# A change to a kernel

A Trainium2 kernel in Tile. Each change is traced through the code before it is run; then its result is given, and at the end why.

## The inputs

The reference program's inputs, by name, type and shape:

~~~text
x: float32 [4096, 512]
adj: int32 [4096, 4096]
L0_gnn_WQ: float32 [512, 512]
L0_gnn_WK: float32 [512, 512]
L0_gnn_WV: float32 [512, 512]
L0_gnn_we: float32 [1, 64]
L0_gnn_be: float32 [1]
L1_gnn_W_self: float32 [512, 512]
L1_gnn_b_self: float32 [512]
L1_gnn_W_nb: float32 [512, 512]
L1_gnn_b_nb: float32 [512]
L1_gnn_W_comb: float32 [1024, 512]
L1_gnn_b_comb: float32 [512]
~~~

## The kernel

This version passes the check below. Parts that the changes do not touch are left out, as marked.

~~~python
from contextlib import ExitStack
import concourse.bass as bass
import concourse.tile as tile
from concourse import mybir
from concourse.bass import ds, ts
from concourse.masks import make_identity
from concourse._compat import with_exitstack
F32 = mybir.dt.float32
BF16 = mybir.dt.bfloat16
I32 = mybir.dt.int32
AF = mybir.ActivationFunctionType
ALU = mybir.AluOpType
# ... lines 13 to 15 left out
P = 128
D = 512
# ... lines 18 to 25 left out
    st = pool.tile([P, n, 6], F32, tag="ln_st", name="ln_st")
# ... lines 27 to 69 left out
):
    nc = tc.nc
    N = x.shape[0]
    KT = N // P
# ... lines 74 to 82 left out
    dram = ctx.enter_context(tc.tile_pool(name="dram", bufs=1, space=DRAM))
# ... lines 84 to 94 left out
    with ExitStack() as l0:
# ... lines 96 to 99 left out
        with ExitStack() as pa:
# ... lines 101 to 113 left out
            for name, w in (("wq", wqT), ("wk", wkT), ("wv", wvT)):
                t = wp.tile([P, NC, D], F32, tag=name, name=name)
                nc.sync.dma_start(t, w.rearrange("(c p) f -> p c f", p=P))
                ws.append(t)
# ... lines 118 to 142 left out
                        pm = psm.tile([P, TB * P], F32, tag="pm", name="pm")
# ... lines 144 to 167 left out
                    pm = psm.tile([P, H, HD], F32, tag="pm", name="pv")
# ... lines 169 to 196 left out
        with ExitStack() as pb:
            bp = pb.enter_context(tc.tile_pool(name="b", bufs=2))
# ... lines 199 to 202 left out
            def load_tile(g, qt):
                qT = bp.tile([P, 2, P], F32, tag="qT", name="qT")
                nc.sync.dma_start(qT, qT_d[g, qt])
                xg = bp.tile([P, 2 * P], F32, tag="xg", name="xg")
                nc.sync.dma_start(xg, x[ts(qt, P), ts(g, 2 * P)])
# ... lines 208 to 214 left out
                return qT, xg, am
# ... lines 216 to 283 left out
            def values(u, k, hT):
# ... lines 285 to 297 left out
                if gi == NG - 1:
# ... lines 299 to 304 left out
                    if pr == 1 and s == 1:
                        xo = bp.tile([P, 2 * P], F32, tag="xo", name="xo")
                        nc.vector.scalar_tensor_tensor(
                            xo, u["o"], 1.0 / H, u["xg"], ALU.mult, ALU.add
                        )
                        nc.gpsimd.dma_start(x1_d[ts(qt, P), ts(g, 2 * P)], xo)
# ... lines 311 to 314 left out
            for ti in range(len(tiles) + 1):
                for pr in range(2):
                    u = None
                    if ti < len(tiles):
                        g, qt = tiles[ti]
                        if pr == 0:
                            qT, xg, am = loaded
# ... lines 322 to 324 left out
                        u = {
                            "at": (g, qt, pr), "qT": qT, "xg": xg, "am": am, "o": o,
# ... lines 327 to 364 left out
    with ExitStack() as l1:
# ... lines 366 to 372 left out
        with ExitStack() as pf:
# ... lines 374 to 380 left out
            with tc.tile_pool(name="foldtmp", bufs=1) as ft:
# ... lines 382 to 392 left out
                        pm = psm.tile([P, D], F32, tag="pm", name="pmw")
# ... lines 394 to 399 left out
                    pm = psm.tile([P, D], F32, tag="pm", name="pmb")
# ... lines 401 to 416 left out
                pg = psm.tile([P, D], F32, tag="pm", name="pg")
                pr_ = psm.tile([P, D], F32, tag="pm", name="pr")
# ... lines 419 to 425 left out
        with ExitStack() as pc:
            cp = pc.enter_context(tc.tile_pool(name="c", bufs=3))
# ... lines 428 to 465 left out
FIRST = 4
GMAX = 10
DENSE = 8
MAGIC = 0x5F3759DF
def stats_of(nc, pool, x, mv):
    st = pool.tile([P, 6], F32, tag="st_s", name="st_s")
# ... lines 472 to 483 left out
):
    nc = tc.nc
    N = x.shape[0]
    KT = N // P
    TB = 2
    NB = KT // TB
    dram = ctx.enter_context(tc.tile_pool(name="sdram", bufs=1, space=DRAM))
# ... lines 491 to 493 left out
    X1_d = dram.tile([N, 2, D], F32, tag="X1_d", name="X1_d")
    cp = ctx.enter_context(tc.tile_pool(name="sconst", bufs=1))
# ... lines 496 to 533 left out
        for at in (HALF_R - N, HALF_R - N // 2, END_R)
# ... lines 535 to 554 left out
    with ExitStack() as pa:
# ... lines 556 to 565 left out
        st = [dict() for _ in range(KT)]
# ... lines 567 to 570 left out
        def load_adj(t):
            halves = []
            for j in range(2):
# ... lines 574 to 579 left out
                halves.append(at)
# ... lines 581 to 654 left out
        def masks(t, j):
# ... lines 656 to 660 left out
            st[t].setdefault("mk", []).append(mk)
# ... lines 662 to 677 left out
        def stats(t):
# ... lines 679 to 721 left out
            pv = ps.tile([P, D], F32, tag="pm", name="pv")
# ... lines 723 to 726 left out
                vs = pool.tile([P, D], F32, tag="gs", name="vs")
# ... lines 728 to 814 left out
        for t in range(XB):
            stats(t)
# ... lines 817 to 819 left out
        for t in range(XB, 2 * XB - 1):
            stats(t)
# ... lines 822 to 826 left out
        for t in range(KT):
# ... lines 828 to 853 left out
            on(stats, t + 2 * XB - 1)
# ... lines 855 to 877 left out
        def more_values(n):
            for t in late_v[:n]:
                at = END_R + len(written) % 4 * D
                written.append(
# ... lines 882 to 900 left out
        pts = [psm.tile([P, HF], F32, tag="pm", name="r_pt") for k in range(2)]
# ... lines 902 to 904 left out
        pps = [psm.tile([P, HF], F32, tag="pm", name="r_pp") for k in range(2)]
# ... lines 906 to 947 left out
        pp = psm.tile([P, 2, KT], F32, tag="pm", name="r_pm")
# ... lines 949 to 960 left out
    with ExitStack() as pb:
        gp = pb.enter_context(tc.tile_pool(name="sg", bufs=4))
        bp = pb.enter_context(tc.tile_pool(name="sb", bufs=2))
        xp = pb.enter_context(tc.tile_pool(name="sbx", bufs=8))
        psq = pb.enter_context(tc.tile_pool(name="spsq", bufs=2, space=PSUM))
        pst = pb.enter_context(tc.tile_pool(name="spst2", bufs=2, space=PSUM))
        psm = pb.enter_context(tc.tile_pool(name="spsm2", bufs=3, space=PSUM))
        psk = pb.enter_context(tc.tile_pool(name="spsk", bufs=1, space=PSUM))
        pb.enter_context(tc.manual_schedule())
        def gather(dst, src, idx, at=0):
# ... lines 971 to 974 left out
            if at:
                beyond.append(last[0])
# ... lines 977 to 979 left out
        def put_rows(dst, r, src):
# ... lines 981 to 988 left out
            puts.append(new)
# ... lines 990 to 1000 left out
        st = [dict() for _ in range(KT)]
        def rows(r):
# ... lines 1003 to 1008 left out
            else:
                km = xp.tile([P, ROWX], F32, tag="km", name="km", bufs=8)
                gather(km, K_d[:, :], perm[:, r : r + 1], D)
            st[r].update(km=km, xg=km[:, M_X:ROWX])
        def query_norm(r):
# ... lines 1014 to 1017 left out
            nc.scalar.activation(
                s["hq"], s["xg"], AF.Relu, bias=smeta[:, r, M_LN + 1 - M_DEG : M_LN + 2 - M_DEG],
# ... lines 1020 to 1031 left out
        def key_gathers(r):
# ... lines 1033 to 1035 left out
            for g0 in range(1, S, GRP):
                g = min(GRP, S - g0)
                if r in fused:
# ... lines 1039 to 1041 left out
                    for i in range(g):
                        todo.append((kv[:, i, :], K_d[:, :], sidx[:, r, g0 + i : g0 + i + 1]))
                    tiles.append((kv[:, :, D:], g0, g))
                    continue
                kg = gp.tile([P, GRP, D], F32, tag="kg", name="kg")
                for i in range(g):
                    todo.append((kg[:, i, :], K_d[:, :], sidx[:, r, g0 + i : g0 + i + 1], D))
                tiles.append((kg[:, :g, :], g0, g))
            st[r]["kg"] = tiles
            return todo
        def value_gathers(r):
            s = st[r]
            s["o"] = xp.tile([P, D], F32, tag="o", name="o", bufs=3)
            return [(s["o"][:, ts(h, HD)], V_h, s["vi"][:, h : h + 1]) for h in range(H)]
        V_h = K_d.rearrange("n (a d) -> (n a) d", d=HD)
        def own_values(r):
            s = st[r]
            s["o"] = xp.tile([P, D], F32, tag="o", name="o", bufs=3)
            if r in wide:
                nc.scalar.copy(s["o"], s["own"][:, 0:D])
            else:
                gather(s["o"], K_d[:, :], perm[:, r : r + 1])
        def scores(r, within):
            s = st[r]
            sc = bp.tile([P, LIST, H], F32, tag="sc", name="sc", bufs=1)
            for kk, g0, g in s["kg"]:
                pr = bp.tile([P, GRP, D], F32, tag="pr", name="pr", bufs=1)
                nc.vector.tensor_tensor(
                    pr[:, :g, :], s["q"].unsqueeze(1).to_broadcast([P, g, D]), kk, ALU.mult
                )
                nc.vector.tensor_reduce(
                    sc[:, g0 : g0 + g, :],
                    pr[:, :g, :].rearrange("p g (h d) -> p g h d", h=H), AX.X, ALU.add,
                )
                if g0:
                    within()
                    within = lambda: None
            s["sc"] = sc
        def winners(r):
            s = st[r]
            S = CAPS[r]
            sc = s["sc"]
            idf = s["km"][:, D : D + LIST]
            pen = s["km"][:, D + M_PEN : D + M_PEN + LIST]
            nc.vector.tensor_tensor(
                sc[:, :S, :], sc[:, :S, :], pen[:, :S].unsqueeze(2).to_broadcast([P, S, H]),
                ALU.add,
            )
            m = bp.tile([P, H], F32, tag="m", name="m")
            nc.vector.tensor_reduce(
                m, sc[:, :S, :].rearrange("p s h -> p h s"), AX.X, ALU.max
            )
            mb = m.unsqueeze(1).to_broadcast([P, S, H])
            if r in fused:
                best = psk.tile([P, LISTV, H], F32, tag="best", name="best")[:, :S, :]
                nc.vector.scalar_tensor_tensor(
                    best, sc[:, :S, :], -TIE, mb, ALU.add, ALU.is_ge,
                    accum_out=cnts[:, r : r + 1],
                )
                for k in range(1, S):
                    nc.vector.copy_predicated(
                        s["o"].rearrange("p (h d) -> p h d", h=H),
                        best[:, k, :].bitcast(I32).unsqueeze(2).to_broadcast([P, H, HD]),
                        big[:, ds(others(r) + (k - 1) * 2 * D, D)].rearrange(
                            "p (h d) -> p h d", h=H
                        ),
                    )
                return
            nc.vector.scalar_tensor_tensor(
                sc[:, :S, :], sc[:, :S, :], -TIE, mb, ALU.add, ALU.is_ge,
                accum_out=cnts[:, r : r + 1],
            )
            nc.vector.tensor_tensor(
                sc[:, :S, :], sc[:, :S, :], idf[:, :S].unsqueeze(2).to_broadcast([P, S, H]),
                ALU.mult,
            )
            win = bp.tile([P, H], F32, tag="win", name="win")
            nc.vector.tensor_reduce(
                win, sc[:, :S, :].rearrange("p s h -> p h s"), AX.X, ALU.add
            )
            nc.vector.tensor_scalar(win, win, float(N - 1), float(VKX // HD), ALU.min, ALU.mult)
# ... lines 1123 to 1133 stand in the diff
                nc.scalar.activation(junk, xo, AF.Copy, scale=-1.0 / D, accum_out=q[:, 0:1])
                nc.scalar.activation(junk, xo, AF.Square, bias=q[:, 0:1], accum_out=q[:, 1:2])
                nc.scalar.activation(q[:, 2:3], q[:, 1:2], AF.Sqrt, bias=epsb, scale=1.0 / D)
                nc.scalar.activation(q[:, 3:4], q[:, 1:2], AF.Identity, bias=epsh, scale=-0.5 / D)
                s.update(xo=xo, sq=q, hn=junk)
                return
            mv = bp.tile([P, 2], F32, tag="mv1", name="mv1")
            stats_of(nc, bp, xo, mv)
            v = bp.tile([P, 1], F32, tag="v1", name="v1")
            nc.vector.tensor_scalar(v, mv[:, 1:2], EPS, None, ALU.add)
            rs = bp.tile([P, 1], F32, tag="rs1", name="rs1")
            nc.scalar.activation(rs, v, AF.Sqrt)
            s.update(xo=xo, mv=mv, v=v, rs=rs)
        def layer1_inverse(r):
            q = st[r]["sq"]
            nc.vector.reciprocal(q[:, 4:5], q[:, 2:3])
        def layer1_norm(r):
            s = st[r]
            if "sq" in s:
                xo, q = s["xo"], s["sq"]
                nc.scalar.activation(q[:, 5:6], q[:, 4:5], AF.Square)
                nc.scalar.activation(q[:, 5:6], q[:, 5:6], AF.Identity, bias=three, scale=q[:, 3:4])
                nc.scalar.activation(q[:, 6:7], q[:, 4:5], AF.Copy, scale=q[:, 5:6])
                nc.scalar.activation(q[:, 7:8], q[:, 6:7], AF.Copy, scale=q[:, 0:1])
                nc.scalar.activation(s["hn"], xo, AF.Relu, bias=q[:, 7:8], scale=q[:, 6:7])
                return
            xo, mv, v, rs = (s[k] for k in ("xo", "mv", "v", "rs"))
            nc.vector.reciprocal(rs, rs)
            newton(nc, bp, v, rs, 1, 1)
            nb = bp.tile([P, 1], F32, tag="nb1", name="nb1")
            nc.vector.scalar_tensor_tensor(nb, mv[:, 0:1], -1.0, rs, ALU.mult, ALU.mult)
            hn = bp.tile([P, D], F32, tag="hn1", name="hn1", bufs=3)
            nc.scalar.activation(hn, xo, AF.Relu, bias=nb, scale=rs)
            s["hn"] = hn
        def layer1_turn(r):
            st[r]["hnp"] = transposed(st[r]["hn"])
        def layer1_copy(r):
            s = st[r]
            s["hT1"] = bp.tile([P, NC, P], F32, tag="hT1", name="hT1")
            nc.scalar.copy(s["hT1"], s["hnp"])
        def layer1(r):
            s = st[r]
            s["pg"] = psm.tile([P, D], F32, tag="pm", name="pg")
            project(s["pg"], s["hT1"], wN)
            s["pr"] = own_product(s)
        def own_product(s):
            pr = psm.tile([P, D], F32, tag="pm", name="pr")
            nc.tensor.matmul(pr, ones[0:1, :], bb[0:1, :], start=True, stop=False)
            for c in range(NC):
                nc.tensor.matmul(pr, s["hT1"][:, c, :], wS[:, c, :], start=False, stop=(c == NC - 1))
            return pr
        def layer1_move(r):
            s = st[r]
            s["gs"] = bp.tile([P, D], F32, tag="gs", name="gs")
            nc.scalar.copy(s["gs"], s["pg"])
        def layer1_out(r):
            s = st[r]
            own = bp.tile([P, D], F32, tag="own", name="own")
            nc.vector.scalar_tensor_tensor(
                own, s["gs"], smeta[:, r, M_RD + 1 - M_DEG : M_RD + 2 - M_DEG], s["pr"],
# ... lines 1194 to 1202 stand in the diff
                for c in range(NC):
                    nc.vector.tensor_copy(
                        fb[:, ts(c, P)], bcs[k][:, c : c + 1].to_broadcast([P, P])
                    )
                fbs.append(fb)
        fbs = []
        biased = []
        def fold(k, i):
            pm = psm.tile([P, D], F32, tag="pm", name="pmw")
            if i < NC:
                left = F[:, ds(2 * k * NC, NC), ts(i, P)]
            else:
                left = fbs[k].rearrange("p (c q) -> p c q", q=P)
            project(pm, left, F[:, ds((2 * k + 1) * NC, NC), :])
            if i < NC:
                nc.scalar.copy((wS, wN)[k][:, i, :], pm)
            else:
                biased.append(pm)
        def fold_bias():
            for pm in biased:
                nc.vector.tensor_tensor(bb, pm, bb, ALU.add)
        between = {
            1: [(1, i) for i in range(NC)], 2: [(0, i) for i in range(NC)],
            3: [(1, NC), (0, NC)],
        }
        def dense_words():
            wg = gp.tile([P, DENSE, SEG], F32, tag="kg", name="wg")
            for r in range(DENSE):
                gather(wg[:, r, :], W_d[:, :], perm[:, r : r + 1])
            return wg
        def dense_turn(wg):
            wT = wp.tile([P, 2, DENSE, P], I32, tag="w_a", name="wT")
            for a in range(0, DENSE, 2):
                pt = pst.tile([P, NC, P], F32, tag="tr", name="tr")
                for h in range(2):
                    for b in range(2):
                        nc.tensor.transpose(pt[:, 2 * h + b, :], wg[:, a + b, ts(h, P)], ident)
                nc.vector.tensor_copy(
                    wT[:, :, a : a + 2, :], pt.rearrange("p (h b) q -> p h b q", h=2)
                )
            return wT
        fused, apart = list(range(VTILE, KT)), list(range(VTILE))
        turns = apart[:FIRST]
        left, last_tiles, m = apart[FIRST:], fused[-3:], KT - FIRST - 3
        n = m - len(left)
        for k in range(m):
            f = (k + 1) * n // m
            turns.append(fused[f - 1] if f > k * n // m else left.pop(0))
        turns += last_tiles
        pos = {r: p for p, r in enumerate(turns)}
        OWN0 = (LISTV - 1) * 2 * D
        OWNS = (KT * D - OWN0) // VKX
        wide = [r for r in fused if r not in last_tiles and pos[r] > 7]
        big = room
        def others(r):
            return (CAPS[KT - 5] - 1) * 2 * D if r >= KT - 4 and r % 2 == 0 else 0
        plan = {k: {} for k in ("value", "stats", "turn", "layer1", "move")}
        ready, tail = [], []
        for r in turns:
            p = pos[r]
            if r in fused:
                ready.append((p + 1, p, r))
            else:
                v = p + 3 if p + 2 > FIRST and turns[p + 2] in apart else p + 2
                plan["value"][r] = v
                ready.append((v + 1, p, r))
        i = 0
        while ready:
            ripe = sorted(e for e in ready if e[0] <= i)
            for e in ripe[: 2 if i >= KT - 4 else 1]:
                ready.remove(e)
                r = e[2]
                plan["stats"][r] = i
                plan["turn"][r] = t = i if i >= KT - 2 else i + 1
                if t + 1 < KT - 1:
                    plan["layer1"][r] = t + 1
                    plan["move"][r] = t + 2
                else:
                    tail.append(r)
            i += 1
        def on(step, i):
            if 0 <= i < KT:
                return step(turns[i])
            return []
        def late(step, kind, i, *args):
            out_ = []
            for r in turns:
                if plan[kind].get(r) == i:
                    out_ += step(r, *args) or []
            return out_
        def tail_turn(r):
            k = tail.index(r)
            at = HALF_R + TAIL0 + k * D
            st[r]["hT1"] = room[:, at : at + D].rearrange("p (c q) -> p c q", q=P)
            nc.scalar.copy(st[r]["hT1"], st[r]["hnp"])
        def tail_product(r):
            s = st[r]
            s["pg"] = psm.tile([P, D], F32, tag="pm", name="pg")
            project(s["pg"], s["hT1"], wN)
        def tail_move(r):
            s = st[r]
            s["gs"] = gsl[tail.index(r) // GRP][:, tail.index(r) % GRP]
# ... lines 1305 to 1310 stand in the diff
            if i == 0:
                load_bias()
            if i == 1:
                wS = wp.tile([P, NC, D], F32, tag="w_b", name="swS")
                wN = bp.tile([P, NC, D], F32, tag="swN", name="swN", bufs=1)
            a, b = on(key_gathers, i), late(value_gathers, "value", i)
            while a or b:
                for q, n in ((a, max(1, round(len(a) / max(1, len(b))))), (b, 1)):
                    for g in q[:n]:
                        gather(*g)
                    del q[:n]
            on(rows, i + 5)
            late(layer1_move, "move", i)
            on(query_copy, i + 2)
            late(layer1_copy, "layer1", i)
            early = [r for r in tail if plan["turn"][r] == i - 1]
            for r in early:
# ... lines 1328 to 1336 stand in the diff
                fold(*part)
            late(layer1, "layer1", i)
            for r in early:
                tail_product(r)
            if i in (-2, -1, 0):
                n = 2
                for t in late_v[:n]:
                    w = values_out(t, values(t, psm), bp, nc.sync)
                    for g in beyond:
                        tc.declare_no_dep(w.ins, g.ins, reason="other columns")
                    written.append(w)
                del late_v[:n]
# ... lines 1349 to 1380 stand in the diff
            e = r
            while e < KT and CAPS[e] == CAPS[r]:
                e += 1
            nc.vector.tensor_scalar(
                over[:, r:e], smeta[:, r:e, 0], float(CAPS[r] - 1), 256.0, ALU.is_gt, ALU.mult
            )
            r = e
        nc.vector.tensor_scalar(cnts, cnts, float(H), 256.0, ALU.not_equal, ALU.mult)
        nc.vector.tensor_tensor(over, over, cnts, ALU.max)
        nc.vector.tensor_tensor(over, over, flags, ALU.max)
        fm = bp.tile([P, 1], F32, tag="fm", name="fm", bufs=1)
        nc.vector.tensor_reduce(fm, over, AX.X, ALU.max)
        nc.vector.tensor_scalar(fm, fm, 256.0, None, ALU.is_ge)
        fps = psk.tile([P, LISTV, H], F32, tag="best", name="fps")[0:1, 0, 0:1]
        nc.tensor.matmul(fps, fm, ones[:, 0:1], start=True, stop=True)
        fi = cp.tile([1, 1], I32, tag="fi", name="fi")
        nc.vector.tensor_copy(fi, fps)
        wT = dense_turn(wg)
        for r in tail:
            s = st[r]
            s["pr"] = own_product(s)
            layer1_out(r)
    with ExitStack() as pd:
        dp = pd.enter_context(tc.tile_pool(name="sd", bufs=4))
        gp = pd.enter_context(tc.tile_pool(name="sdg", bufs=3))
        psd = pd.enter_context(tc.tile_pool(name="spsd", bufs=1, space=PSUM))
        order = pd.enter_context(ExitStack())
        order.enter_context(tc.manual_schedule())
        dacc = [psd.tile([P, D], F32, tag=f"da{r}", name="da") for r in range(DENSE)]
        masks, keys = {}, {}
        def dense_mask(s):
            mk = gp.tile([P, 2, DENSE, P], F32, tag="mk", name="mk")
            nc.vector.tensor_scalar(
                mk.rearrange("p h b q -> p (h b q)").bitcast(I32),
                wT.rearrange("p h b q -> p (h b q)"), 22 - s, 0x40000000,
                ALU.logical_shift_left, ALU.bitwise_and,
            )
            masks[s] = mk
        def dense_keys(s):
            gk = gp.tile([P, 2, D], F32, tag="gk", name="gk")
            nc.scalar.dma_start(
                gk, G_d[ds(s * SEG, SEG), :].rearrange("(h p) f -> p h f", p=P)
            )
            keys[s] = gk
        def dense_sum(s):
            todo = [(h, r) for h in range(2) for r in range(DENSE)]
            if s == NPL - 1:
                todo.sort(key=lambda hr: hr[1])
            for h, r in todo:
                nc.tensor.matmul(
                    dacc[r], masks[s][:, h, r, :], keys[s][:, h, :],
                    start=(s == 0 and h == 0), stop=(s == NPL - 1 and h == 1),
                )
        def load_x1(r):
            x1 = dp.tile([P, 2, D], F32, tag="x1", name="x1", bufs=DENSE + 5)
            nc.sync.dma_start(x1, X1_d[ts(r, P), :, :])
            return x1
        def finish(r, acc, by, x1):
            x1, y = x1[:, 0, :], x1[:, 1, :]
            nc.vector.scalar_tensor_tensor(y, acc, by, y, ALU.mult, ALU.add)
            nc.vector.scalar_tensor_tensor(y, y, 0.0, x1, ALU.max, ALU.add)
            done.append((r, y))
        def put():
            put_rows(out[:, :], *done.pop(0))
        def total(g, n):
            acc = dp.tile([P, D], F32, tag="acc", name="acc", bufs=2)
            nc.vector.tensor_reduce(
                acc, g[:, 0:n, :].rearrange("p n f -> p f n"), AX.X, ALU.add
            )
            return acc
        def halved(g, n):
            while n > 1:
                h = n // 2
                nc.vector.tensor_tensor(
                    g[:, 0:h, :], g[:, 0:h, :], g[:, n - h : n, :], ALU.add
                )
                n -= h
            return g[:, 0, :]
        half = cp.tile([P, DENSE], F32, tag="half", name="half")
        nc.vector.tensor_scalar(half, smeta[:, 0:DENSE, M_RD - M_DEG], 0.5, None, ALU.mult)
        done = []
        puts.clear()
        for s in range(NPL):
            dense_keys(s)
        ahead = 3
        for s in range(ahead):
            dense_mask(s)
            dense_sum(s)
        s = ahead
        calls = 0
        pace = 11
# ... lines 1472 to 1478 stand in the diff
            for i in range(n):
# ... lines 1480 to 1485 stand in the diff
            while s < NPL and calls >= pace * (s - 2):
                dense_mask(s)
                dense_sum(s)
# ... lines 1489 to 1495 stand in the diff
    return nc.values_load(fi[0:1, 0:1], min_val=0, max_val=P)
def kernel_body(tc, *args):
    left = sparse_path(tc, *args)
    with tc.If(left > 0):
        general_path(tc, *args)
def program(arrays):
    import concourse.bacc as _bacc
    nc = _bacc.Bacc("TRN2", target_bir_lowering=False, num_devices=1)
    args = [
        nc.dram_tensor(n, a.shape, mybir.dt.from_np(a.dtype), kind="ExternalInput").ap()
        for n, a in arrays.items()
    ]
    args.append(
        nc.dram_tensor("out_dram", arrays["x_dram"].shape, F32, kind="ExternalOutput").ap()
    )
    with tile.TileContext(nc) as tc:
        kernel_body(tc, *args)
    return nc
def layout(inputs):
    import numpy as np
    names = [
        ("x", False), ("adj", False), ("L0_gnn_WQ", True), ("L0_gnn_WK", True),
        ("L0_gnn_WV", True), ("L0_gnn_we", False), ("L0_gnn_be", False),
        ("L1_gnn_W_self", True), ("L1_gnn_b_self", False), ("L1_gnn_W_nb", True),
        ("L1_gnn_b_nb", False), ("L1_gnn_W_comb", False), ("L1_gnn_b_comb", False),
    ]
    return {
        f"{n}_dram": np.ascontiguousarray(np.asarray(inputs[n]).T if t else np.asarray(inputs[n]))
        for n, t in names
    }
def kernel(**inputs):
    from concourse.bass_utils import run_bass_kernel_spmd as _run
    arrays = layout(inputs)
    r = _run(program(arrays), [arrays], core_ids=[0])
    return r.results[0]["out_dram"]
~~~

## The check

Each version is built for the chip and then run in the instruction-level simulator with its race detector on. The run must end, and the outputs must be finite and agree with the reference within bounds. A version can fail by a data race, a semaphore race, a deadlock, NaN or inf, wrong values, a read of memory that it has not written, or a refusal by the build. The simulator fills memory that was never written with NaN and refuses most reads of bytes that still belong to an earlier tile. Tile gives a tile its slot at its first write; tiles of one tag take their slots in the order in which the code first writes them, while other ready work may be reordered; a deadlock over slots is found when the kernel is built.

## Change 1, to the kernel above

~~~diff
--- before.py
+++ after.py
@@ -1123,11 +1123,16 @@
             vi = xp.tile([P, H], I32, tag="vi", name="vi")
             nc.vector.tensor_tensor(vi, win, hio, ALU.add)
             s["vi"] = vi
+        def layer1_xo(r):
+            s = st[r]
+            s["xo"] = xp.tile([P, D], F32, tag="xo", name="xo", bufs=2)
+            nc.vector.tensor_tensor(s["xo"], s["xg"], s["o"], ALU.add)
+            nc.sync.dma_start(X1_d[ts(r, P), 0, :], s["xo"])
         def layer1_stats(r, by_vector=False):
             s = st[r]
-            xo = xp.tile([P, D], F32, tag="xo", name="xo", bufs=2)
-            nc.vector.tensor_tensor(xo, s["xg"], s["o"], ALU.add)
-            nc.sync.dma_start(X1_d[ts(r, P), 0, :], xo)
+            if "xo" not in s:
+                layer1_xo(r)
+            xo = s["xo"]
             if not by_vector:
                 q = bp.tile([P, 8], F32, tag="q1", name="q1", bufs=3)
                 junk = bp.tile([P, D], F32, tag="hn1", name="hn1", bufs=3)
@@ -1194,9 +1199,10 @@
                 ALU.mult, ALU.add,
             )
             nc.sync.dma_start(X1_d[ts(r, P), 1, :], own)
-        def scatter(r):
+        def scatter(r, kept=False):
             put_rows(G_d[:, :], r, st[r]["gs"])
-            st[r] = None
+            if not kept:
+                st[r] = None
         def load_bias():
             for k in range(2):
                 fb = bp.tile([P, D], F32, tag="own", name="fb")
@@ -1305,6 +1311,7 @@
             nc.scalar.copy(s["gs"], s["pg"])
             put_rows(G_d[:, :], r, s["gs"])
         TAIL0 = KT * D // 2 - len(tail) * D
+        outs = []
         for i in range(-5, KT):
             if i == -3:
                 load_fold(0)
@@ -1328,9 +1335,7 @@
                 tail_turn(r)
             if i >= 0 and turns[i] in fused:
                 own_values(turns[i])
-            late(layer1_stats, "stats", i, i >= KT - 2)
-            if i >= KT - 2:
-                late(layer1_norm, "stats", i)
+            late(layer1_stats, "stats", i)
             on(query_norm, i + 4)
             on(query, i + 1)
             for part in between.get(i, ()):
@@ -1349,32 +1354,43 @@
             if i == max(between) + 1:
                 fold_bias()
             def within():
+                late(layer1_inverse, "stats", i)
                 if i < KT - 2:
-                    late(layer1_inverse, "stats", i)
-                late(layer1_out, "move", i)
+                    late(layer1_out, "move", i)
             if i >= 0:
                 scores(turns[i], within)
-            late(scatter, "move", i)
+            late(scatter, "move", i, i >= KT - 2)
             if i == KT - 2:
                 wg = dense_words()
                 gsl = [gp.tile([P, GRP, D], F32, tag="kg", name="gs") for _ in range(2)]
             on(winners, i)
-            if i < KT - 2:
-                late(layer1_norm, "stats", i)
+            if i >= KT - 2:
+                for r in turns:
+                    if plan["move"].get(r) == i:
+                        outs.append(r)
+            late(layer1_norm, "stats", i)
             on(query_turn, i + 3)
             late(layer1_turn, "turn", i)
             for r in early:
                 tail_move(r)
+        late(layer1_xo, "stats", KT)
+        for r in tail:
+            if plan["turn"][r] == KT - 1:
+                tail_turn(r)
+                tail_product(r)
         late(layer1_stats, "stats", KT, True)
         late(layer1_norm, "stats", KT)
         for r in tail:
-            if plan["turn"][r] < KT - 1:
-                continue
+            if plan["turn"][r] == KT - 1:
+                tail_move(r)
+        for r in tail:
             if plan["turn"][r] == KT:
                 layer1_turn(r)
-            tail_turn(r)
-            tail_product(r)
-            tail_move(r)
+                tail_turn(r)
+                tail_product(r)
+                tail_move(r)
+        for r in outs:
+            layer1_out(r)
         over = bp.tile([P, KT], F32, tag="over", name="over", bufs=1)
         r = 0
         while r < KT:
@@ -1472,7 +1488,7 @@
         x1s = {}
         for r in range(DENSE, KT):
             n = CAPS[r] - 1
-            for q in [*range(r, min(r + 4, KT)), *(range(DENSE) if r == KT - 1 else ())]:
+            for q in [*range(r, min(r + 4, KT)), *(range(DENSE) if r == KT - 2 else ())]:
                 if q not in x1s:
                     x1s[q] = load_x1(q)
             gg = room[:, ds(r % 3 * GMAX * D, GMAX * D)].rearrange("p (n f) -> p n f", f=D)
@@ -1480,6 +1496,10 @@
                 gather(gg[:, i, :], G_d[:, :], sidx[:, r, i + 1 : i + 2])
             if len(done) > 1:
                 put()
+            if r == KT - 1:
+                for k in range(DENSE // 2):
+                    finish(k, dacc[k], half[:, k : k + 1], x1s.pop(k))
+                    put()
             acc = (total if r < KT - 1 else halved)(gg, n)
             finish(r, acc, smeta[:, r, M_RD - M_DEG : M_RD + 1 - M_DEG], x1s.pop(r))
             calls += n + 1
@@ -1489,7 +1509,7 @@
                 s += 1
         while done:
             put()
-        for k in range(DENSE):
+        for k in range(DENSE // 2, DENSE):
             finish(k, dacc[k], half[:, k : k + 1], x1s.pop(k))
             put()
         order.close()
~~~

### Trace

1. The hunks in order.
 - `layer1_xo` is split out of `layer1_stats`: tag `xo` (bufs=2) and the store into `X1_d[.., 0, :]`.
 - `scatter(r, kept)` may leave `st[r]` alive.
 - `outs = []` is a new list.
 - Statistics at i >= KT-2 go from the vector form to the `q1` form, and `layer1_norm` moves after `winners`.
 - `within()` always runs `layer1_inverse`, but `layer1_out` only for i < KT-2. Tiles whose move falls at KT-2 or KT-1 join `outs`.
 - After the loop: `layer1_xo`, then the turn and product of tails with turn KT-1, the vector statistics of KT, the moves, and last `layer1_out` for `outs`. This touches PSUM tag `pm` (`spsm2`, bufs=3) and SBUF tags `gs` and `own` (`sb`, bufs=2).
 - Dense phase: x1 rows 0..7 load at r = KT-2; four dense rows finish at r = KT-1.

2. `layer1_xo`. `if "xo" not in s: layer1_xo(r)` writes `s["xo"]` before it is read as `xo`. At KT the explicit call comes first and the name is then present. The operands are those of the removed lines: two SBUF inputs and an SBUF output on VectorE. This closes.

3. Inverse and norm at KT-2 and KT-1. The `q1` form writes q[:,0:4], `layer1_inverse` writes q[:,4:5] from q[:,2:3] inside `within`, and `layer1_norm` then reads q[:,4:5] after `winners`. `within` is called after the first group with g0 nonzero. `key_gathers` starts groups at `range(1, S, GRP)`, so such a group exists for S > 1. For i = KT no inverse runs, but `late(layer1_stats, "stats", KT, True)` takes the vector form, so "sq" is absent and `layer1_norm` takes the reciprocal path. This closes.

4. How many tiles reach `outs`? The plan must be run by hand. `22 - s` is a shift amount for s < NPL. `gg` uses 3*GMAX*D = 15360 columns of `room`, which is consistent with KT = 32. The count below needs only offsets from KT.
 - Positions 0, 1, 2 have v = p+2 and become ready at 3, 4, 5. From i = 3 one tile per i gets statistics, until `2 if i >= KT - 4`.
 - The last three are fused and ready at KT-2, KT-1 and KT.

5. Case n >= m/2 (at least half of the middle tiles fused). At k = 1, f = 2n//m >= 1, so position 5 is fused and position 3 has v = 5, ready 6. No i from 3 on is empty. Through KT-5 that handles KT-7 tiles, leaving 7: four middle ones and the last three. Which of the four are not ripe at KT-4?
 - Position KT-4 is always fused (k = m-1 gives f = n) and ready at KT-3.
 - For n > m/2, k = m-2 is fused as well, so KT-5 is ready at KT-4.
 - KT-6, if apart, is ready at KT-3. KT-7, if apart, has turns[KT-5] fused, so v = p+2 and it is ready at KT-4.
 At most two are unripe, so two are ripe, and `plan["stats"]` = KT-4 for two tiles.

6. Case m/3 < n < m/2. Position 5 is apart, so position 3 gets v = 6 and ready 7, and i = 6 has nothing ripe. Five middle tiles remain at KT-4. Unripe are KT-4, KT-5 (apart, ready KT-2) and at most KT-7, as KT-6 is fused. Two are ripe again. VTILE is in a left-out line. Only a mix with under a third fused, or a boundary such as exactly half, could give one tile.

7. Consequences of two at KT-4. For them turn = KT-3, and t+1 = KT-2 < KT-1 gives layer1 = KT-2 and move = KT-1. Call them A and B. The tile with statistics at KT-5, call it X, has layer1 = KT-3 and move = KT-2. Tiles with statistics from KT-3 on have t+1 >= KT-1 and are tail. So `outs` = [X, A, B].

8. SBUF tag `gs`: `s["gs"] = bp.tile([P, D], F32, tag="gs", name="gs")` in pool `sb` with bufs=2. Does the third tile find a slot?
 - i = KT-2, `layer1_move(X)`: gsX takes a slot. Its readers are `put_rows` in `scatter` and `layer1_out(X)`. The latter now stands in `for r in outs` after the loop.
 - i = KT-1, `layer1_move(A)`: gsA takes the second slot, also held until `layer1_out(A)`.
 - i = KT-1, `layer1_move(B)`: `nc.scalar.copy(s["gs"], s["pg"])` is the first write of gsB and needs a slot. Both belong to tiles whose last reader is after the loop.
 Before the change, `layer1_out(X)` ran in `within` of KT-2, so gsX was freed once `put_rows` in `scatter` had read it too.

9. Can VectorE still reach `layer1_out(X)` while ScalarE waits on gsB? The pool runs under `tc.manual_schedule()`, read here as keeping each engine's code order. The Trainium skill's PSUM page states that the ScalarE and VectorE queues are strict FIFO.
 - VectorE, before `outs`, has `layer1_norm` for the tile with statistics at KT: `nc.vector.reciprocal(rs, rs)`.
 - That waits for `nc.scalar.activation(rs, v, AF.Sqrt)`, which stands after the loop on ScalarE, behind gsB's copy.
 - gsB's copy waits for gsX or gsA, hence for `layer1_out` on VectorE, behind the reciprocal.
 The cycle closes: ScalarE copy, VectorE `layer1_out`, VectorE reciprocal, ScalarE Sqrt, ScalarE copy.

10. PSUM tag `pm`, 3 slots, gives a second view. `s["pr"]` of X, A and B all now live until `outs`. At KT-2 the products ask for pgA, prA, pgB, prB while prX is held. pgB takes pgA's slot after A's move, and prB needs pgB's slot after B's move, which is stuck. Even with a third `gs` slot, prX, prA and prB would fill the tag. `tail_product` at KT-1 would then wait for `layer1_out`, while `tail_move`'s ScalarE copy stands before that same Sqrt. The second cycle has the same shape.

11. Remaining places. `own` is written and stored within `layer1_out`, two slots, no holding. `kept` keeps `st[r]` for `outs`, so no access to None occurs. For x1 at r = KT-2, live tiles are at most two in `done`, KT-2, KT-1 and eight dense: 12 of DENSE+5 = 13. The early `finish(k, dacc[k])` at KT-1 needs `dense_sum(NPL-1)` to precede it in code. That rests on `pace` and on CAPS, whose values are left out, so this stays open, and it comes later than the finding.

12. Weighing. The slot cycle over `gs`, backed by the one over `pm`, holds on every schedule that keeps engine order, given two tiles at KT-4. Both main mixes give that; only an extreme mix escapes. Tile is said to find such a slot deadlock at the build, before any value could go wrong. The forecast is a deadlock, the doubt being the unseen VTILE.

Verdict before the run: it deadlocks (chance of passing: 14 in 100).

### Result

The version deadlocked.

~~~text
DeadlockException: Deadlock detected!
Tile pr_6926 (needed by I-6927, InstMatmult from kernel.py::1186) is waiting for a slot of tag 'pm' of pool 'spsm2' (bufs=3); all of that tag's slots are held by pg_6921, pr_6817, pr_6915.
Tile gs_7017 (needed by I-7018, InstTensorCopy from kernel.py::1193) is waiting for a slot of tag 'gs' (without tag= or offset=, a tile's tag is its name) of pool 'sb' (bufs=2); all of that tag's slots are held by gs_6886, gs_7015.
If the tiles on a line above must be live at the same time, raise bufs= for their tag or give some of them another tag.
  line 1549, in kernel: r = _run(program(arrays), [arrays], core_ids=[0])
  line 1531, in program: with tile.TileContext(nc) as tc:
~~~

## Trying a fix

Steps 7, 8 and 10 found it. Held gs_6886 and pr_6817 are X's; gs_7015, pr_6915 are A's; pg_6921 is B's; waiting gs_7017, pr_6926 are B's. X must be released in `within` at KT-2; A and B alone may stay deferred, leaving one rotating `pm` slot.

~~~diff
--- before.py
+++ after.py
@@ -1356,14 +1356,14 @@
             def within():
                 late(layer1_inverse, "stats", i)
-                if i < KT - 2:
+                if i < KT - 1:
                     late(layer1_out, "move", i)
             if i >= 0:
                 scores(turns[i], within)
-            late(scatter, "move", i, i >= KT - 2)
+            late(scatter, "move", i, i >= KT - 1)
             if i == KT - 2:
                 wg = dense_words()
                 gsl = [gp.tile([P, GRP, D], F32, tag="kg", name="gs") for _ in range(2)]
             on(winners, i)
-            if i >= KT - 2:
+            if i >= KT - 1:
                 for r in turns:
                     if plan["move"].get(r) == i:
~~~

X's output no longer holds its `gs` and `pm` slots when A and B move. Two `gs` slots then hold A and B. Their `pr` tiles fill two of three `pm` slots, and each tail `pg` uses the third, freed by its `tail_move` before the last Sqrt. A hidden fault may remain: the early `finish(k, dacc[k])` needs all dense sums issued, which rests on unprinted CAPS. That doubt keeps the chance below certainty. Chance of passing: 77 in 100.

The patched version passed the check.

The run confirms that freeing X's slots early ends the deadlock; the patched version was not run on a chip. The patch cures the fault for the check. It gives up X's deferral and keeps A's and B's. "must be released in `within`" is too strong: a later VectorE place in KT-2 was not tried. "before the last Sqrt" is false for tails turned at KT-1 or KT: their `tail_move` stands after it. Which of the named tiles are X's, A's and B's rests on step 7's tile mix, since `VTILE` is in a left-out line.

## Why change 1 failed

The rule comes from the message: a tag has `bufs` slots, and a new tile waits while all of them are held. A slot is released after its tile's last access. For the tiles in `outs`, `layer1_out` is the last reader of both `s["gs"]` and `s["pr"]`. Before the change, `within()`, which `scores` calls for `i >= 0`, ran it for every move, so X's slots were freed at KT-2 and A's and B's at KT-1. After the change the slots of X could be freed only by a `layer1_out` that stands on VectorE behind `nc.vector.reciprocal(rs, rs)`. That waits for a Sqrt that stands on ScalarE behind the copy into B's `gs`, and the copy waits for the slot. A tile may outlive the loop if each later tile of its tag finds another slot, or if its last reader does not stand behind work that depends on the tile that waits.

On a chip. The build stops while the instructions are being ordered, so no program exists and nothing reaches a chip.

The trace in hindsight. The forecast was right. Steps 7 to 9 decided it, and step 10 showed the same hold in `pm`. Steps 5 to 7 rested on a tile mix left out with VTILE; the result is consistent with two tiles at KT-4. Step 9 rested on a reading of `manual_schedule` as code order, which the result fits but does not prove. Step 11's doubt about the early `finish(k, dacc[k]` is settled for the simulator: the patched version keeps those lines. Step 10's variant with a third `gs` slot was not run; the patched version carries A's and B's `pr` tiles past the loop, but not X's.

To carry over. When a change moves a tile's last reader later in code under a fixed engine order, count how many tiles of each tag that reader uses are then live against `bufs`, and check whether the reader stands behind work that waits for those slots.
